# A change to a kernel

A Trainium2 kernel in Tile for eight cores. Each change is traced through the code before it is run; then its result is given, and at the end why.

## The inputs

From the reference program:

~~~python
kernel_name = 'mk_macaron_d1_jaxref_r4_d8c627'
~~~

The reference program's inputs, by name, type and shape, before any split over the cores:

~~~text
L0_attn_resid: bfloat16 [4, 1024, 512]
L0_attn_norm_w: bfloat16 [512]
L0_attn_W_skip: bfloat16 [512, 1024]
L0_attn_W_in: bfloat16 [512, 1024]
L0_attn_conv_w: bfloat16 [4, 1, 1024]
L0_attn_conv_b: bfloat16 [1024]
L0_attn_W_delta_1: bfloat16 [1024, 128]
L0_attn_W_delta_2: bfloat16 [128, 1024]
L0_attn_b_delta_2: bfloat16 [1024]
L0_attn_W_B: bfloat16 [1024, 16]
L0_attn_W_C: bfloat16 [1024, 16]
L0_attn_A_log: bfloat16 [1024, 16]
L0_attn_W_D: bfloat16 [1024]
L0_attn_W_out: bfloat16 [1024, 512]
L0_ffn_W_up: bfloat16 [2048, 512]
L0_ffn_W_gate: bfloat16 [2048, 512]
L0_ffn_W_down: bfloat16 [512, 2048]
~~~

## The kernel

This version passes the check below. Lines that stand in the diff are not repeated here, as marked.

~~~python
import numpy as np
import concourse.bass as bass
from concourse import mybir
bf = mybir.dt.bfloat16
f32 = mybir.dt.float32
A = mybir.AluOpType
AF = mybir.ActivationFunctionType
AX = mybir.AxisListType
RG = [list(range(8))]
AB = ("core_a", "core_b")
ABH = ("core_a", "core_b", "hbm")
# ... lines 12 to 17 stand in the diff
        "L0_attn_W_skip": (None, "hbm"),
        "L0_attn_W_in": (None, "hbm"),
        "L0_attn_conv_w": (None, None, "hbm"),
        "L0_attn_conv_b": ("hbm",),
        "L0_attn_W_delta_1": ("hbm", None),
        "L0_attn_W_delta_2": (None, "hbm"),
        "L0_attn_b_delta_2": ("hbm",),
        "L0_attn_W_B": ("hbm", None),
        "L0_attn_W_C": ("hbm", None),
        "L0_attn_A_log": ("hbm", None),
        "L0_attn_W_D": ("hbm",),
        "L0_attn_W_out": ("hbm", None),
        "L0_ffn_W_up": (ABH, None),
        "L0_ffn_W_gate": (ABH, None),
        "L0_ffn_W_down": (None, ABH),
    }
def kernel(tc, ins, outs):
    nc = tc.nc
    V, G, S, P = nc.vector, nc.gpsimd, nc.scalar, nc.tensor
    out = outs[0]
    sb = tc.sbuf_pool(name="const", bufs=1)
    with (
        tc.sbuf_pool(name="const", bufs=1) as cp,
        tc.sbuf_pool(name="work", bufs=2) as wp,
        tc.sbuf_pool(name="hp", bufs=3) as hp,
        tc.psum_pool(name="ps", bufs=4) as ps,
        tc.psum_pool(name="psb", bufs=3) as psb,
        tc.psum_pool(name="psy", bufs=1) as psy,
    ):
        def allgather(dst, src):
            with tc.collective(replica_groups=RG, shared_outs=[dst], sems=1) as cc:
                inc = cc.remote_dma_broadcast_einops(
                    dst, src, remote_sem=cc.sems[0], repeat="R p f -> S p R f")
                cc.wait_inc(cc.sems[0], inc, acquire=[dst])
        ta = wp.tile([128, 8, 512], bf, name="ta", tag="rv", bufs=2)
        tb = wp.tile([128, 8, 512], bf, name="tb", tag="rv", bufs=2)
        tq1 = wp.tile([128, 2048], bf, name="tq1", tag="dB", bufs=4)
        tq2 = wp.tile([128, 2048], bf, name="tq2", tag="dB", bufs=4)
        wu = ta[:, 0:2, :]
        wg = ta[:, 2:4, :]
        wd = ta[:, 4:6, :].rearrange("p a (b e) -> p (a b) e", e=256)
        junk = ta[:, 6:8, :].rearrange("p a d -> p (a d)")
        nc.sync.dma_start(out=wu, in_=ins["L0_ffn_W_up"].rearrange("(a p) d -> p a d", p=128))
        nc.scalar.dma_start(out=wg, in_=ins["L0_ffn_W_gate"].rearrange("(a p) d -> p a d", p=128))
        nc.sync.dma_start(out=wd, in_=ins["L0_ffn_W_down"].rearrange("(a p) e -> p a e", p=128))
        par_sp = nc.sync.partition_id() % 2
        xs = []
        resid = ins["L0_attn_resid"]
        for c, (st, L) in enumerate(CHUNKS):
            T = L // 2
            xc = cp.tile([128, 512], bf, name=f"x{c}")
            nc.sync.dma_start(
                out=xc[:], in_=resid[0, st:st + L, :].rearrange("(j t) d -> j t d", j=2)[bass.ds(par_sp, 1), :, :].rearrange("j t d -> (j t) d"))
            xs.append(xc)
        par_v = nc.vector.partition_id() % 2
        pb_v = (nc.vector.partition_id() // 2) * 2
        ident = cp.tile([128, 128], bf, name="ident")
        idn = nc.inline_tensor(np.eye(128, dtype=np.float32))
        nc.gpsimd.dma_start(out=ident[:], in_=idn[:])
        ones = cp.tile([128, 128], f32, name="ones")
        G.memset(ones[:], 1.0)
        negh = cp.tile([128, 1], f32, name="negh")
        G.memset(negh[:], -0.5)
        stats = cp.tile([128, 3], f32, name="stats")
        V.tensor_reduce(out=stats[:, 0:1], in_=wu.rearrange("p a d -> p (a d)"), op=A.add, axis=AX.X, apply_absolute_value=True)
        S.activation(junk, wg.rearrange("p a d -> p (a d)"), AF.Abs, accum_out=stats[:, 1:2])
        V.tensor_reduce(out=stats[:, 2:3], in_=wd.rearrange("p a d -> p (a d)"), op=A.add, axis=AX.X, apply_absolute_value=True)
        stall = cp.tile([128, 8, 3], f32, name="stall")
        allgather(stall[:], stats[:])
        raws = []
        for iw, (w, na, nb) in enumerate(((wu, 2, 4), (wg, 2, 4), (wd, 4, 2))):
            pt = ps.tile([128, 1024], bf, name="pt", tag="w")
            for b_ in range(nb):
                for a_ in range(na):
                    k_ = b_ * na + a_ if iw == 2 else a_ * nb + b_
                    P.transpose(pt[:, k_ * 128:(k_ + 1) * 128], w[:, a_, b_ * 128:(b_ + 1) * 128], ident[:])
            raw = tb[:, iw * 2:iw * 2 + 2, :].rearrange("p a d -> p (a d)")
            S.copy(raw, pt[:])
            raws.append(raw)
        pst = ps.tile([128, 24], f32, name="pst", tag="w")
        P.matmul(pst[:], ones[:], stall[:].rearrange("p r k -> p (r k)"), start=True, stop=True)
        tot = cp.tile([128, 3], f32, name="tot")
        V.tensor_reduce(out=tot[:], in_=pst[:].rearrange("p (r k) -> p k r", k=3), op=A.add, axis=AX.X)
        scl = cp.tile([128, 3], f32, name="scl")
        V.tensor_scalar(out=scl[:], in0=tot[:], scalar1=1.0 / (2048 * 512), scalar2=1e-8, op0=A.mult, op1=A.add)
        thr = cp.tile([128, 3], f32, name="thr")
        V.tensor_scalar(out=thr[:], in0=scl[:], scalar1=0.5, scalar2=None, op0=A.mult)
        nthr = cp.tile([128, 3], f32, name="nthr")
        V.tensor_scalar(out=nthr[:], in0=scl[:], scalar1=-0.5, scalar2=None, op0=A.mult)
        fs = cp.tile([128, 1], f32, name="fs")
        V.tensor_scalar(out=fs[:], in0=scl[:, 0:1], scalar1=scl[:, 1:2], scalar2=0.25, op0=A.mult, op1=A.mult)
        V.tensor_scalar(out=fs[:], in0=fs[:], scalar1=scl[:, 2:3], scalar2=None, op0=A.mult)
        q1 = tq1[:]
        q2 = tq2[:, 0:1024]
        wq1 = cp.tile([128, 2, 8, 1024], bf, name="wq1")
        wq2 = cp.tile([128, 8, 1024], bf, name="wq2")
        def quant(dst, src, tmp, k):
            V.tensor_scalar(out=tmp, in0=src, scalar1=nthr[:, k:k + 1], scalar2=None, op0=A.is_lt)
            V.scalar_tensor_tensor(out=dst, in0=src, scalar=thr[:, k:k + 1], in1=tmp, op0=A.is_gt, op1=A.subtract)
        for a_ in range(2):
            for k in range(2):
                quant(q1[:, a_ * 1024 + k * 512:a_ * 1024 + (k + 1) * 512], raws[k][:, a_ * 512:(a_ + 1) * 512],
                      (junk, tq2[:, 1024:2048])[k][:, a_ * 512:(a_ + 1) * 512], k)
            allgather(wq1[:, a_, :, :], q1[:, a_ * 1024:(a_ + 1) * 1024])
        quant(q2, raws[2], tb[:, 6:8, :].rearrange("p a d -> p (a d)"), 2)
        allgather(wq2[:], q2)
        vrow = wp.tile([8, 512], bf, name="vrow", tag="th")
        nc.scalar.dma_start(out=vrow[0:4, :], in_=ins["L0_attn_conv_w"].rearrange("k o e -> k (o e)"))
        nc.scalar.dma_start(out=vrow[4:5, :], in_=ins["L0_attn_conv_b"][:].unsqueeze(0))
        nc.scalar.dma_start(out=vrow[5:6, :], in_=ins["L0_attn_b_delta_2"][:].unsqueeze(0))
        nc.scalar.dma_start(out=vrow[6:7, :], in_=ins["L0_attn_W_D"][:].unsqueeze(0))
        nc.scalar.dma_start(out=vrow[7:8, :], in_=ins["L0_attn_norm_w"][:].unsqueeze(0))
        win = cp.tile([128, 4, 512], bf, name="win")
        wsk = cp.tile([128, 4, 512], bf, name="wsk")
        w1 = cp.tile([128, 4, 128], bf, name="w1")
        w2 = cp.tile([128, 512], bf, name="w2")
        wbc = cp.tile([128, 4, 32], bf, name="wbc")
        alog = cp.tile([128, 4, 16], bf, name="alog")
        wout = cp.tile([128, 4, 512], bf, name="wout")
        cbm = cp.tile([128, 512], bf, name="cbm")
        G.memset(cbm[:], 0.0)
        nc.scalar.dma_start(out=win[:], in_=ins["L0_attn_W_in"].rearrange("(a p) e -> p a e", p=128))
        nc.scalar.dma_start(out=wsk[:], in_=ins["L0_attn_W_skip"].rearrange("(a p) e -> p a e", p=128))
        nc.scalar.dma_start(out=w1[:], in_=ins["L0_attn_W_delta_1"].rearrange("(a p) e -> p a e", p=128))
        nc.scalar.dma_start(out=w2[:], in_=ins["L0_attn_W_delta_2"][:, :])
        nc.scalar.dma_start(out=wbc[:, :, 0:16], in_=ins["L0_attn_W_B"].rearrange("(a p) e -> p a e", p=128))
        nc.scalar.dma_start(out=wbc[:, :, 16:32], in_=ins["L0_attn_W_C"].rearrange("(a p) e -> p a e", p=128))
        nc.scalar.dma_start(out=alog[:], in_=ins["L0_attn_A_log"].rearrange("(a p) e -> p a e", p=128))
        nc.scalar.dma_start(out=wout[:], in_=ins["L0_attn_W_out"].rearrange("(a p) e -> p a e", p=128))
        nc.scalar.dma_start(out=cbm[0:1, :], in_=ins["L0_attn_conv_b"][:].unsqueeze(0))
        pv = ps.tile([128, 4, 8], bf, name="pv", tag="w")
        for a_ in range(4):
            P.transpose(pv[:, a_, :], vrow[:, a_ * 128:(a_ + 1) * 128], ident[0:8, 0:8])
        vt = cp.tile([128, 4, 8], f32, name="vt")
        V.tensor_copy(vt[:], pv[:])
        wD = cp.tile([128, 4], f32, name="wD")
        G.tensor_scalar(out=wD[:], in0=vt[:, :, 6], scalar1=0.5, scalar2=None, op0=A.mult)
        for a_ in range(4):
            G.tensor_scalar(out=win[:, a_, :], in0=win[:, a_, :], scalar1=vt[:, a_, 7:8], scalar2=None, op0=A.mult)
            G.tensor_scalar(out=wsk[:, a_, :], in0=wsk[:, a_, :], scalar1=vt[:, a_, 7:8], scalar2=None, op0=A.mult)
        G.tensor_scalar(out=w1[:], in0=w1[:], scalar1=0.5, scalar2=None, op0=A.mult)
        G.tensor_scalar(out=wbc[:, :, 0:16], in0=wbc[:, :, 0:16], scalar1=0.5, scalar2=None, op0=A.mult)
        G.tensor_scalar(out=wbc[:, :, 16:32], in0=wbc[:, :, 16:32], scalar1=0.25, scalar2=None, op0=A.mult)
        A3 = cp.tile([128, 4, 16], f32, name="A3")
        S.activation(A3[:], alog[:], AF.Exp)
        V.tensor_scalar(out=A3[:], in0=A3[:], scalar1=-1.0, scalar2=None, op0=A.mult)
        dgw = cp.tile([128, 4, 4, 128], bf, name="dgw")
        dgD = cp.tile([128, 4, 128], bf, name="dgD")
        for et in range(NE):
            for k in range(4):
                V.tensor_scalar(out=dgw[:, et, k, :], in0=ident[:], scalar1=vt[:, et, k:k + 1], scalar2=None, op0=A.mult)
            V.tensor_scalar(out=dgD[:, et, :], in0=ident[:], scalar1=wD[:, et:et + 1], scalar2=None, op0=A.mult)
        onesb = cp.tile([128, 256], bf, name="onesb")
        G.memset(onesb[:], 1.0)
        bcp = cp.tile([128, 2, 128], bf, name="bcp")
        G.memset(bcp[:], 0.0)
        NA = 4
        abuf = []
        for i in range(NA):
            at = cp.tile([128, 2, 256], f32, name=f"a{i}")
            G.memset(at[:], 0.0)
            abuf.append(at)
# ... lines 180 to 251 stand in the diff
            else:
                V.tensor_copy(xp[:, :, 0:4], state[c - 1]["xp"][:, :, L:L + 4])
            cs["xp"] = xp
            V.tensor_copy(
                xp[:, :, 4:L + 4].rearrange("p k (j t) -> p j k t", j=2),
                rv[:, bass.ds(pb_v, 2), :].rearrange("p j (k t) -> p j k t", k=4))
            yield
        def stB(c):
            st, L = CHUNKS[c]
            cs = state[c]
            xp = cs["xp"]
# ... lines 263 to 285 stand in the diff
            for et in range(NE):
                P.matmul(p1[:, 0:256], w1[:, et, :], xi[:, et, :], start=(et == 0), stop=(et == 3))
# ... lines 288 to 293 stand in the diff
            for h2 in range(2):
                pk = ps.tile([128, 2, L], f32, name="pk", tag="w")
                for e2 in range(2):
# ... lines 297 to 338 stand in the diff
                if c == 0:
                    for n in range(NS):
                        V.tensor_scalar(out=dB[j][:, n, :], in0=ident[:], scalar1=bcp[:, j, n:n + 1], scalar2=None, op0=A.mult)
                else:
# ... lines 343 to 406 stand in the diff
            yg = cs["yg"]
            rr = []
            for j in range(2):
                s3 = wp.tile([128, 512], bf, name="s3", tag="s3")
# ... lines 411 to 420 stand in the diff
            for j in range(2):
                V.tensor_tensor(out=tz[:, j:j + 1, :], in0=rr[j][:, bass.ds(pb_v, 1), :], in1=rr[j][:, bass.ds(pb_v + 1, 1), :], op=A.add)
            V.tensor_tensor(out=x2[:].unsqueeze(1), in0=cs["xy"][:].unsqueeze(1), in1=tz[:, bass.ds(par_v, 1), :], op=A.add)
            o = wp.tile([128, 512], bf, name="o", tag="o", bufs=1)
            yield from ffn(x2, o)
            r4 = wp.tile([128, 8, 512], bf, name="r4", tag="rv", bufs=2)
            allgather(r4[:], o[:])
# ... lines 428 to 458 stand in the diff
~~~

## The check

Each version is built for the chip and then run in the instruction-level simulator with its race detector on. The run must end, and the outputs must be finite and agree with the reference within bounds. A version can fail by a data race, a semaphore race, a deadlock, NaN or inf, wrong values, a read of memory that it has not written, or a refusal by the build. The simulator fills memory that was never written with NaN and refuses most reads of bytes that still belong to an earlier tile. Tile gives a tile its slot at its first write; tiles of one tag take their slots in the order in which the code first writes them, while other ready work may be reordered; a deadlock over slots is found when the kernel is built.

## Change 1, to the kernel above

~~~diff
--- before.py
+++ after.py
@@ -12,6 +12,7 @@
 CHUNKS = [(0, 256), (256, 256), (512, 256), (768, 256)]
 NE = 4
 NS = 16
+HID = 1
 def input_shard_spec():
     return {
         "L0_attn_resid": (AB, None, None),
@@ -180,72 +181,81 @@
         hst = cp.tile([128, 4, 16], bf, name="hst")
         sgu = cp.tile([128, 1], f32, name="sgu")
         V.tensor_scalar(out=sgu[:], in0=scl[:, 0:1], scalar1=0.5, scalar2=None, op0=A.mult)
-        def ln_stats(x, tag):
+        def norm(x, xn):
             bs = wp.tile([128, 6], f32, name="bs", tag="bs")
             V.bn_stats(bs[:], x)
             mv = wp.tile([128, 2], f32, name="mv", tag="mv")
             V.bn_aggr(mv[:], bs[:])
-            ve = wp.tile([128, 1], f32, name="ve", tag="ve")
-            G.tensor_scalar(out=ve[:], in0=mv[:, 1:2], scalar1=1e-5, scalar2=None, op0=A.add)
             r = wp.tile([128, 1], f32, name="r", tag="r")
-            G.tensor_tensor(out=r[:], in0=ve[:], in1=negh[:], op=A.pow)
+            V.tensor_scalar(out=r[:], in0=mv[:, 1:2], scalar1=1e-5, scalar2=-0.5, op0=A.add, op1=A.pow)
+            V.tensor_scalar(out=xn, in0=x, scalar1=mv[:, 0:1], scalar2=r[:], op0=A.subtract, op1=A.mult)
             return mv, r
         def transposed(xn, dst):
             pt = ps.tile([128, 4, 128], bf, name="ptx", tag="w")
             for k in range(4):
                 P.transpose(pt[:, k, :], xn[:, k * 128:(k + 1) * 128], ident[:])
+            yield
             S.copy(dst, pt[:].rearrange("p k t -> p (k t)"))
+            yield
         def ffn(x, res):
-            mv, r = ln_stats(x[:], "f")
             xn = wp.tile([128, 512], bf, name="xn", tag="xn")
-            V.tensor_scalar(out=xn[:], in0=x[:], scalar1=mv[:, 0:1], scalar2=r[:], op0=A.subtract, op1=A.mult)
+            norm(x[:], xn[:])
+            yield
             xT = wp.tile([128, 512], bf, name="xT", tag="xT")
-            transposed(xn, xT[:])
-            yield
-            hid = wp.tile([128, 16, 128], bf, name="hid", tag="hid", bufs=1)
-            for g in range(4):
-                pu = ps.tile([128, 512], f32, name="pu", tag="w")
-                pg = ps.tile([128, 512], f32, name="pg", tag="w")
-                for off, pp in ((0, pu), (512, pg)):
-                    for i in range(4):
-                        mt = g * 4 + i
-                        for dk in range(4):
-                            c0 = off + dk * 128
-                            P.matmul(pp[:, i * 128:(i + 1) * 128], wq1[:, mt // 8, mt % 8, c0:c0 + 128], xT[:, dk * 128:(dk + 1) * 128], start=(dk == 0), stop=(dk == 3))
-                th = wp.tile([128, 512], bf, name="th", tag="th")
-                S.activation(th[:], pu[:], AF.Tanh, scale=sgu[:])
+            yield from transposed(xn, xT[:])
+            hid = wp.tile([128, 16, 128], bf, name="hid", tag="hid", bufs=HID)
+            def mm(g, off, pp):
+                for i in range(4):
+                    mt = g * 4 + i
+                    for dk in range(4):
+                        c0 = off + dk * 128
+                        P.matmul(pp[:, i * 128:(i + 1) * 128], wq1[:, mt // 8, mt % 8, c0:c0 + 128], xT[:, dk * 128:(dk + 1) * 128], start=(dk == 0), stop=(dk == 3))
+            def combine(g, th, pu, pg):
                 vv = wp.tile([128, 512], bf, name="vv", tag="vv")
                 V.scalar_tensor_tensor(out=vv[:], in0=th[:], scalar=1.0, in1=pu[:], op0=A.add, op1=A.mult)
                 V.tensor_tensor(out=hid[:, g * 4:(g + 1) * 4, :].rearrange("p m t -> p (m t)"), in0=vv[:], in1=pg[:], op=A.mult)
-                yield
+            prev = None
+            for g in range(4):
+                if prev:
+                    combine(*prev)
+                pu = ps.tile([128, 512], f32, name="pu", tag="w")
+                mm(g, 0, pu)
+                yield
+                th = wp.tile([128, 512], bf, name="th", tag="th")
+                S.activation(th[:], pu[:], AF.Tanh, scale=sgu[:])
+                pg = ps.tile([128, 512], f32, name="pg", tag="w")
+                mm(g, 512, pg)
+                yield
+                prev = (g, th, pu, pg)
+            combine(*prev)
             pd = ps.tile([128, 512], f32, name="pd", tag="w")
             for mt in range(16):
                 P.matmul(pd[:], hid[:, mt, :], wq2[:, mt % 8, (mt // 8) * 512:(mt // 8 + 1) * 512], start=(mt == 0), stop=(mt == 15))
+                if mt % 4 == 3:
+                    yield
             V.scalar_tensor_tensor(out=res[:], in0=pd[:], scalar=fs[:], in1=x[:], op0=A.mult, op1=A.add)
-            yield
         state = {}
         def stA(c):
             st, L = CHUNKS[c]
             cs = state.setdefault(c, {})
             x1 = wp.tile([128, 512], f32, name="x1", tag="x1", bufs=4)
             yield from ffn(xs[c], x1)
-            mv, r1 = ln_stats(x1[:], "m")
-            q_ = wp.tile([128, 1], f32, name="q_", tag="q_")
-            G.tensor_tensor(out=q_[:], in0=r1[:], in1=r1[:], op=A.mult)
-            G.tensor_scalar(out=q_[:], in0=q_[:], scalar1=mv[:, 1:2], scalar2=1e-5, op0=A.mult, op1=A.add)
-            r2 = wp.tile([128, 1], f32, name="r2", tag="r2")
-            G.tensor_tensor(out=r2[:], in0=q_[:], in1=negh[:], op=A.pow)
             ln = wp.tile([128, 512], bf, name="ln", tag="ln", bufs=1)
-            V.tensor_scalar(out=ln[:], in0=x1[:], scalar1=mv[:, 0:1], scalar2=r1[:], op0=A.subtract, op1=A.mult)
+            mv, r1 = norm(x1[:], ln[:])
+            q_ = wp.tile([128, 2], f32, name="q_", tag="q_")
+            V.tensor_scalar(out=q_[:, 0:1], in0=mv[:, 1:2], scalar1=r1[:], scalar2=r1[:], op0=A.mult, op1=A.mult)
+            V.tensor_scalar(out=q_[:, 1:2], in0=q_[:, 0:1], scalar1=1e-5, scalar2=-0.5, op0=A.add, op1=A.pow)
             xr = wp.tile([128, 512], bf, name="xr", tag="xn")
-            V.tensor_scalar(out=xr[:], in0=ln[:], scalar1=r2[:], scalar2=None, op0=A.mult)
-            xy = x1
-            G.tensor_tensor(out=xy[:], in0=x1[:], in1=ln[:], op=A.add)
-            cs["xy"] = xy
+            V.tensor_scalar(out=xr[:], in0=ln[:], scalar1=q_[:, 1:2], scalar2=None, op0=A.mult)
+            G.tensor_tensor(out=x1[:], in0=x1[:], in1=ln[:], op=A.add)
+            cs["xy"] = x1
+            yield
             s1 = wp.tile([128, 512], bf, name="s1", tag="s1")
-            transposed(xr, s1[:])
+            yield from transposed(xr, s1[:])
             rv = wp.tile([128, 8, 512], bf, name="rv", tag="rv", bufs=2)
             allgather(rv[:], s1[:])
+            yield
+            yield
             xp = wp.tile([128, 4, L + 4], bf, name="xp", tag="xp")
             if c == 0:
                 V.memset(xp[:, :, 0:4], 0.0)
@@ -263,23 +273,36 @@
             xi = wp.tile([128, 4, L], bf, name="xi", tag="xi")
             sk = wp.tile([128, 4, L], bf, name="sk", tag="sk")
             cs["sk"], cs["xi"] = sk, xi
-            for et in range(NE):
+            def silu2(dst, pp, name):
+                fl = pp[:].rearrange("p a l -> p (a l)")
+                th = wp.tile([128, 512], bf, name=name, tag="th")
+                S.activation(th[:], fl, AF.Tanh, scale=0.5)
+                yield
+                V.scalar_tensor_tensor(out=dst.rearrange("p a l -> p (a l)"), in0=th[:], scalar=1.0, in1=fl, op0=A.add, op1=A.mult)
+            def inproj(et):
                 px = ps.tile([128, L + 4], f32, name="px", tag="w")
                 for dk in range(4):
                     P.matmul(px[:], win[:, dk, et * 128:(et + 1) * 128], xp[:, dk, :], start=(dk == 0), stop=(dk == 3))
-                xe = wp.tile([128, L + 4], bf, name="xe", tag="xe")
-                S.copy(xe[:], px[:])
-                if et % 2 == 0:
-                    pc = ps.tile([128, 2, L], f32, name="pc", tag="w")
+                return px
+            def conv(et, pc, xe):
                 o = pc[:, et % 2, :]
                 P.matmul(o, cbm[:, et * 128:(et + 1) * 128], onesb[:, 0:L], start=True, stop=False)
                 for k in range(4):
                     P.matmul(o, dgw[:, et, k, :], xe[:, k + 1:k + 1 + L], start=False, stop=(k == 3))
+            px, pend, pc = inproj(0), None, None
+            yield
+            for et in range(NE):
+                xe = wp.tile([128, L + 4], bf, name="xe", tag="xe")
+                S.copy(xe[:], px[:])
+                if et + 1 < NE:
+                    px = inproj(et + 1)
+                yield
+                if et % 2 == 0:
+                    pc = ps.tile([128, 2, L], f32, name="pc", tag="w")
+                conv(et, pc, xe)
                 if et % 2 == 1:
-                    th = wp.tile([128, 512], bf, name="thc", tag="th")
-                    fl = pc[:].rearrange("p a l -> p (a l)")
-                    S.activation(th[:], fl, AF.Tanh, scale=0.5)
-                    V.scalar_tensor_tensor(out=xi[:, et - 1:et + 1, :].rearrange("p a l -> p (a l)"), in0=th[:], scalar=1.0, in1=fl, op0=A.add, op1=A.mult)
+                    yield
+                    yield from silu2(xi[:, et - 1:et + 1, :], pc, "thc")
             yield
             s2 = wp.tile([128, 320], bf, name="s2", tag="s2")
             p1 = ps.tile([128, 320], f32, name="p1", tag="w")
@@ -288,6 +311,7 @@
             for j in range(2):
                 for et in range(NE):
                     P.matmul(p1[:, 256 + j * 32:288 + j * 32], xi[:, et, j * 128:(j + 1) * 128], wbc[:, et, :], start=(et == 0), stop=(et == 3))
+            yield
             S.copy(s2[:], p1[:])
             r2v = wp.tile([128, 8, 320], bf, name="r2v", tag="rv", bufs=2)
             allgather(r2v[:], s2[:])
@@ -297,42 +321,24 @@
                     et = h2 * 2 + e2
                     for dk in range(4):
                         P.matmul(pk[:, e2, :], wsk[:, dk, et * 128:(et + 1) * 128], xp[:, dk, 4:], start=(dk == 0), stop=(dk == 3))
-                th = wp.tile([128, 512], bf, name="thk", tag="th")
-                fl = pk[:].rearrange("p a l -> p (a l)")
-                S.activation(th[:], fl, AF.Tanh, scale=0.5)
-                V.scalar_tensor_tensor(out=sk[:, h2 * 2:h2 * 2 + 2, :].rearrange("p a l -> p (a l)"), in0=th[:], scalar=1.0, in1=fl, op0=A.add, op1=A.mult)
-            yield
-            pair = r2v[:, bass.ds(pb_v, 2), :]
+                yield
+                yield from silu2(sk[:, h2 * 2:h2 * 2 + 2, :], pk, "thk")
+            yield
             d1 = wp.tile([128, 256], bf, name="d1", tag="d1")
             V.tensor_tensor(out=d1[:].unsqueeze(1), in0=r2v[:, bass.ds(pb_v, 1), 0:256], in1=r2v[:, bass.ds(pb_v + 1, 1), 0:256], op=A.add)
             V.tensor_tensor(out=bcp[:, :, 0:32].unsqueeze(1), in0=r2v[:, bass.ds(pb_v, 1), 256:320].rearrange("p r (j n) -> p r j n", j=2),
                             in1=r2v[:, bass.ds(pb_v + 1, 1), 256:320].rearrange("p r (j n) -> p r j n", j=2), op=A.add)
-            sa = wp.tile([128, 4, L], f32, name="sa", tag="sa", bufs=1)
-            dl = wp.tile([128, 4, L], f32, name="dl", tag="dl")
+            yield
+            pzs = []
             for h2 in range(2):
                 pz = ps.tile([128, 2, L], f32, name="pz", tag="w")
                 for e2 in range(2):
                     et = h2 * 2 + e2
                     P.matmul(pz[:, e2, :], w2[:, et * 128:(et + 1) * 128], d1[:], start=True, stop=True)
-                for e2 in range(2):
-                    et = h2 * 2 + e2
-                    S.activation(sa[:, et, :], pz[:, e2, :], AF.Abs, bias=vt[:, et, 5:6])
-                    S.activation(dl[:, et, :], pz[:, e2, :], AF.Relu, bias=vt[:, et, 5:6])
-            S.activation(sa[:], sa[:], AF.Exp, scale=-1.0)
-            S.activation(sa[:], sa[:], AF.Ln, bias=1.0)
-            E_ = V if c == 0 else G
-            E_.tensor_tensor(out=dl[:], in0=dl[:], in1=sa[:], op=A.add)
-            u = wp.tile([128, 4, L], bf, name="u", tag="u", bufs=1)
-            E_.tensor_tensor(out=u[:], in0=dl[:], in1=xi[:], op=A.mult)
-            cs["dl"] = dl
-            yield
-            uT = wp.tile([128, 2, 512], bf, name="uT", tag="uT")
-            pt = ps.tile([128, 2, 512], bf, name="ptu", tag="w")
-            for j in range(2):
-                for et in range(NE):
-                    P.transpose(pt[:, j, et * 128:(et + 1) * 128], u[:, et, j * 128:(j + 1) * 128], ident[:])
-            S.copy(uT[:], pt[:])
-            cs["uT"] = uT
+                pzs.append(pz)
+            pct = ps.tile([128, 256], bf, name="pct", tag="w")
+            for j in range(2):
+                P.transpose(pct[:, j * 128:(j + 1) * 128], bcp[:, j, :], ident[:])
             dB = []
             for j in range(2):
                 dB.append(wp.tile([128, 16, 128], bf, name="dB", tag="dB", bufs=4))
@@ -343,64 +349,116 @@
                     G.tensor_tensor(out=dB[j][:], in0=ident[:].unsqueeze(1).broadcast_to([128, NS, 128]),
                                     in1=bcp[:, j, 0:NS].unsqueeze(2).broadcast_to([128, NS, 128]), op=A.mult)
             cs["dB"] = dB
-            pct = ps.tile([128, 256], bf, name="pct", tag="w")
-            for j in range(2):
-                P.transpose(pct[:, j * 128:(j + 1) * 128], bcp[:, j, :], ident[:])
+            yield
             ct = wp.tile([128, 256], bf, name="ct", tag="ct", bufs=1)
             S.copy(ct[:], pct[:])
+            sa = wp.tile([128, 4, L], f32, name="sa", tag="sa", bufs=1)
+            dl = wp.tile([128, 4, L], f32, name="dl", tag="dl")
+            for et in range(NE):
+                pz = pzs[et // 2]
+                S.activation(sa[:, et, :], pz[:, et % 2, :], AF.Abs, bias=vt[:, et, 5:6])
+                S.activation(dl[:, et, :], pz[:, et % 2, :], AF.Relu, bias=vt[:, et, 5:6])
+            yield
+            S.activation(sa[:], sa[:], AF.Exp, scale=-1.0)
+            S.activation(sa[:], sa[:], AF.Ln, bias=1.0)
             cr = []
-            for n2 in range(8):
+            def cmm(n2):
                 if n2 % 4 == 0:
                     cr.append(wp.tile([128, 8, L], bf, name="cr", tag="cr", bufs=4))
                 pr = ps.tile([128, 2, L], f32, name="pr", tag="w")
                 for k in range(2):
                     n = 16 + n2 * 2 + k
                     P.matmul(pr[:, k, :], ident[:, n:n + 1].broadcast_to([128, 128]), ct[:], start=True, stop=True)
+                return n2, pr
+            def cev(n2, pr):
                 S.copy(cr[n2 // 4][:, n2 % 4 * 2:n2 % 4 * 2 + 2, :], pr[:])
-            cs["cr"] = cr
+            pr = cmm(0)
+            yield
+            V.tensor_tensor(out=dl[:], in0=dl[:], in1=sa[:], op=A.add)
+            u = wp.tile([128, 4, L], bf, name="u", tag="u", bufs=1)
+            V.tensor_tensor(out=u[:], in0=dl[:], in1=xi[:], op=A.mult)
+            cs["dl"] = dl
+            cev(*pr)
+            pr = cmm(1)
+            yield
+            uT = wp.tile([128, 2, 512], bf, name="uT", tag="uT")
+            pt = ps.tile([128, 2, 512], bf, name="ptu", tag="w")
+            for j in range(2):
+                for et in range(NE):
+                    P.transpose(pt[:, j, et * 128:(et + 1) * 128], u[:, et, j * 128:(j + 1) * 128], ident[:])
+            cev(*pr)
+            pr = cmm(2)
             if c > 0:
                 e0 = wp.tile([128, 4, 16], f32, name="e0", tag="e0", bufs=1)
-                G.tensor_tensor(out=e0[:], in0=A3[:], in1=dl[:, :, 0:1].broadcast_to([128, 4, 16]), op=A.mult)
-                S.activation(e0[:], e0[:], AF.Exp)
+                V.tensor_tensor(out=e0[:], in0=A3[:], in1=dl[:, :, 0:1].broadcast_to([128, 4, 16]), op=A.mult)
                 cs["e0"] = e0
             yield
-        def scan(c):
-            st, L = CHUNKS[c]
+            S.copy(uT[:], pt[:])
+            cs["uT"] = uT
+            cs["cr"] = cr
+            for n2 in range(3, 8):
+                cev(*pr)
+                pr = cmm(n2)
+                if n2 == 3 and c > 0:
+                    S.activation(e0[:], e0[:], AF.Exp)
+                yield
+            cev(*pr)
+            yield
+        NCH = len(CHUNKS)
+        items = [(c, et, q, s) for c in range(NCH) for et in range(NE) for q in range(4) for s in range(2)]
+        live = {}
+        cur = {}
+        def prep(i):
+            c, et, q, s = items[i]
+            L = CHUNKS[c][1]
             cs = state[c]
-            dl, uT, dB, cr = cs["dl"], cs["uT"], cs["dB"], cs["cr"]
-            yg = wp.tile([128, 4, L], bf, name="yg", tag="yg", bufs=1)
-            ia = 0
-            for et in range(NE):
-                py = psy.tile([128, L], f32, name="py", tag="y")
-                P.matmul(py[:], dgD[:, et, :], cs["xi"][:, et, :], start=True, stop=False)
-                if c > 0:
-                    v0 = wp.tile([128, 16], bf, name="v0", tag="v0")
-                    G.tensor_tensor(out=v0[:], in0=cs["e0"][:, et, :], in1=hst[:, et, :], op=A.mult)
-                for q in range(4):
-                    h = hp.tile([128, 4, L], bf, name="h", tag="h")
-                    for s in range(2):
-                        n0 = q * 4 + s * 2
-                        ub = psb.tile([128, 2, L], f32, name="ub", tag="ub")
-                        for j in range(2):
-                            P.matmul(ub[:, :, j * 128:(j + 1) * 128], uT[:, j, et * 128:(et + 1) * 128], dB[j][:, n0:n0 + 2, :], start=True, stop=(j == 1 or c == 0))
-                            if j == 0 and c > 0:
-                                P.matmul(ub[:, :, 0:1], ident[:], v0[:, n0:n0 + 2].unsqueeze(2), start=False, stop=True)
-                        at = abuf[ia % NA]
-                        ia += 1
-                        for k in range(2):
-                            S.activation(at[:, k, 1:L], dl[:, et, 1:L], AF.Exp, scale=A3[:, et, n0 + k:n0 + k + 1])
-                        V.tensor_tensor_scan(h[:, s * 2:s * 2 + 2, :].rearrange("p n l -> p (n l)"), at[:].rearrange("p n l -> p (n l)"),
-                                             ub[:].rearrange("p n l -> p (n l)"), 0.0, op0=A.mult, op1=A.add)
-                    if c < len(CHUNKS) - 1:
-                        G.tensor_copy(hst[:, et, q * 4:q * 4 + 4].unsqueeze(2), h[:, :, L - 1:L])
-                    hc = hp.tile([128, 4, L], bf, name="hc", tag="hc")
-                    eng = V if q == 3 else G
-                    eng.tensor_tensor(out=hc[:], in0=h[:], in1=cr[q // 2][:, q % 2 * 4:q % 2 * 4 + 4, :], op=A.mult)
-                    for k in range(4):
-                        P.matmul(py[:], ident[:], hc[:, k, :], start=False, stop=(q == 3 and k == 3))
-                    yield
-                V.tensor_tensor(out=yg[:, et, :], in0=py[:], in1=cs["sk"][:, et, :], op=A.mult)
-            cs["yg"] = yg
+            if c > 0 and q == 0 and s == 0:
+                v0 = wp.tile([128, 16], bf, name="v0", tag="v0")
+                V.tensor_tensor(out=v0[:], in0=cs["e0"][:, et, :], in1=hst[:, et, :], op=A.mult)
+                cs["v0"] = v0
+            n0 = q * 4 + s * 2
+            ub = psb.tile([128, 2, L], f32, name="ub", tag="ub")
+            for j in range(2):
+                P.matmul(ub[:, :, j * 128:(j + 1) * 128], cs["uT"][:, j, et * 128:(et + 1) * 128], cs["dB"][j][:, n0:n0 + 2, :], start=True, stop=(j == 1 or c == 0))
+                if j == 0 and c > 0:
+                    P.matmul(ub[:, :, 0:1], ident[:], cs["v0"][:, n0:n0 + 2].unsqueeze(2), start=False, stop=True)
+            at = abuf[i % NA]
+            for k in range(2):
+                S.activation(at[:, k, 1:L], cs["dl"][:, et, 1:L], AF.Exp, scale=A3[:, et, n0 + k:n0 + k + 1])
+            live[i] = (at, ub)
+        def accum(i):
+            c, et, q, s = items[i]
+            cs = state[c]
+            L = CHUNKS[c][1]
+            if q == 0:
+                cs["py"] = psy.tile([128, L], f32, name="py", tag="y")
+                P.matmul(cs["py"][:], dgD[:, et, :], cs["xi"][:, et, :], start=True, stop=False)
+            hc = live.pop(("hc", i))
+            for k in range(4):
+                P.matmul(cs["py"][:], ident[:], hc[:, k, :], start=False, stop=(q == 3 and k == 3))
+        def gate(i):
+            c, et, q, s = items[i]
+            cs = state[c]
+            if et == 0:
+                cs["yg"] = wp.tile([128, 4, CHUNKS[c][1]], bf, name="yg", tag="yg", bufs=1)
+            V.tensor_tensor(out=cs["yg"][:, et, :], in0=cs["py"][:], in1=cs["sk"][:, et, :], op=A.mult)
+        def scan(i):
+            c, et, q, s = items[i]
+            cs = state[c]
+            L = CHUNKS[c][1]
+            at, ub = live.pop(i)
+            if s == 0:
+                cur["h"] = hp.tile([128, 4, L], bf, name="h", tag="h")
+            h = cur["h"]
+            V.tensor_tensor_scan(h[:, s * 2:s * 2 + 2, :].rearrange("p n l -> p (n l)"), at[:].rearrange("p n l -> p (n l)"),
+                                 ub[:].rearrange("p n l -> p (n l)"), 0.0, op0=A.mult, op1=A.add)
+            if s == 1:
+                if c < NCH - 1:
+                    S.copy(hst[:, et, q * 4:q * 4 + 4].unsqueeze(2), h[:, :, L - 1:L])
+                hc = hp.tile([128, 4, L], bf, name="hc", tag="hc")
+                eng = V if q == 3 else G
+                eng.tensor_tensor(out=hc[:], in0=h[:], in1=cs["cr"][q // 2][:, q % 2 * 4:q % 2 * 4 + 4, :], op=A.mult)
+                live[("hc", i)] = hc
         def post(c):
             st, L = CHUNKS[c]
             cs = state[c]
@@ -411,10 +469,13 @@
                 po = ps.tile([128, 512], f32, name="po", tag="w")
                 for et in range(NE):
                     P.matmul(po[:], yg[:, et, j * 128:(j + 1) * 128], wout[:, et, :], start=(et == 0), stop=(et == 3))
+                yield
                 S.activation(s3[:], po[:], AF.Copy, scale=0.5)
                 r3 = wp.tile([128, 8, 512], bf, name="r3", tag="rv", bufs=2)
                 allgather(r3[:], s3[:])
                 rr.append(r3)
+            yield
+            yield
             yield
             x2 = cs["xy"]
             tz = wp.tile([128, 2, 512], bf, name="tz", tag="tz", bufs=1)
@@ -428,31 +489,41 @@
             for b in range(4):
                 nc.sync.dma_start(out=out[b, st:st + L, :].rearrange("(j t) d -> t j d", j=2), in_=r4[:, 2 * b:2 * b + 2, :])
             yield
-        def drain(g):
-            for _ in g:
-                pass
-        NCH = len(CHUNKS)
-        A_N, B_N, POST_N = 7, 4, 8
-        def chain(*gs):
+        done = object()
+        def run(*gs):
+            gs = list(gs)
+            while gs:
+                gs = [g for g in gs if next(g, done) is not done]
+        def then(*gs):
             for g in gs:
                 yield from g
-        def weave(main, nmain, sides):
-            side, n, acc = chain(*[g for g, _ in sides]), sum(k for _, k in sides), 0.0
-            for _ in main:
-                acc += n / nmain
-                while acc >= 1.0:
-                    acc -= 1.0
-                    next(side, None)
-            drain(side)
-        drain(stA(0))
-        weave(stB(0), B_N, [(stA(1), A_N)])
-        for c in range(NCH):
-            sides = []
-            if c + 1 < NCH:
-                sides.append((stB(c + 1), B_N))
-            if c > 0:
-                sides.append((post(c - 1), POST_N))
-            if c + 2 < NCH:
-                sides.append((stA(c + 2), A_N))
-            weave(scan(c), 15, sides)
-        drain(post(NCH - 1))
+        E = mybir.EngineType
+        with tc.manual_schedule(engines={E.PE, E.Activation, E.DVE}):
+            run(stA(0))
+            run(stB(0), stA(1))
+            prep(0)
+            prep(1)
+            PER = 2 * 4 * NE
+            LAG = 2
+            sideF = then(stA(2), stA(3), *[post(c) for c in range(NCH - 1)])
+            sideB = None
+            for i, (c, et, q, s) in enumerate(items):
+                if i % PER == 0 and c + 1 < NCH:
+                    sideB = stB(c + 1)
+                if i % PER == PER - 2 and i + 2 < len(items):
+                    run(sideB)
+                if i + 2 < len(items):
+                    prep(i + 2)
+                scan(i)
+                k = i - LAG
+                if k >= 0 and items[k][3] == 1:
+                    accum(k)
+                if k >= 1 and items[k - 1][2:] == (3, 1):
+                    gate(k - 1)
+                next(sideB, None)
+                next(sideF, None)
+            n = len(items)
+            accum(n - 1)
+            gate(n - 1)
+            run(sideF)
+            run(post(NCH - 1))
~~~

### Trace

1. The diff, hunk by hunk.
 - `HID = 1` sets the bufs of tag "hid".
 - `ln_stats` becomes `norm`: tags bs, mv, r; the power moves from GpSimd to VectorE.
 - `transposed` becomes a generator with two yields.
 - `ffn` is split into `mm` and `combine`: PSUM tag "w" (4 slots), tags th, vv, hid.
 - `stA` gets more yields and a two-column `q_`.
 - `stB` is split into short pieces: `inproj`, `conv`, `silu2`, `pzs`, `pct`, `cmm`/`cev`.
 - `scan(c)` becomes `prep`, `scan`, `accum`, `gate` over 128 `items`: psb "ub" (3), psy "y" (1), hp "h" and "hc" (3), "yg" (1).
 - `post` gets more yields.
 - The driver becomes `run`, `then` and a loop under `tc.manual_schedule(engines={E.PE, E.Activation, E.DVE})`.

2. `norm` on VectorE: does the power read the right values? `mv[:, 1:2]` plus 1e-5, raised to -0.5, gives 1/sqrt(var+eps), as the two GpSimd lines did. `q_[:, 0:1]` is var·r·r and `q_[:, 1:2]` is (that+1e-5)^-0.5, equal to the old `r2`. Both columns are written before `xr` reads column 1. The arithmetic agrees.

3. `ffn`: does `combine` read the right group? `prev = (g, th, pu, pg)` is taken at the end of trip g and consumed at the start of trip g+1; the last goes after the loop. For g=0 nothing is consumed; for g=3, `combine` fills `hid[:, 12:16]`, and `pd` then reads all 16 blocks. At most two "w" slots are held by one ffn when `combine` runs, and they are free before the next `pu`. This closes.

4. `inproj`/`conv`: `px` for et+1 is made after `S.copy(xe, px)` of et, so `conv(et, pc, xe)` uses its own `xe`. `pc` is new at et 0 and 2, written in both halves, and read by `silu2` after et 1 and 3. `pend` is unused. This closes.

5. Scan indices. PER = 2·4·4 = 32, so `items[0..31]` is chunk 0, `items[32..63]` chunk 1. `prep(i+2)` runs before `scan(i)`, so up to three "ub" tiles are live against 3 slots: at i=0, tiles 0, 1, 2. At i=1 tile 3 takes the slot of tile 0, whose reader `scan(0)` is traced before it. `abuf[i % 4]` is likewise reused only after its scan. `accum(k)` for k=1 runs at i=3 and pops `("hc", 1)`, stored at i=1. These counts close.

6. `py` has one slot. `gate(7)` runs where k-1=7, so k=8 and i=10; the next `py` comes in `accum(9)` at i=11. The reader is traced before the new tile, so within the scan alone this order works.

7. `next(sideB, None)`: `sideB` is set to `stB(1)` at i=0 before any `next`. At i=30, 62, 94 `run(sideB)` drains it before `prep(i+2)` needs the next chunk's `uT`. At i=126 the guard `i + 2 < len(items)` is false. This closes.

8. "yg" has `bufs=1`. Question: is chunk 0's `yg` read by `post(0)` before chunk 1's `yg` is first written? The write: `gate` makes a new tile when `et == 0`, which for chunk 1 is item 32+7 = 39; k-1=39 gives k=40, i=42. The read: `post(0)` is third in `sideF = then(stA(2), stA(3), ...)`, advanced once per i.

9. Yields of one `stA`: in `ffn`, 1 after `norm`, 2 in `transposed`, 4·2 = 8 in the group loop, 4 in the `pd` loop, 15 in all. Then 1 after `cs["xy"]`, 2 in the second `transposed`, 2 after the allgather, and 1 at the end. The total is 21. So calls i=0..20 stop in `stA(2)`, calls 21..41 in `stA(3)`, and call 42 enters `post(0)`.

10. At i=42 the loop traces `gate(39)` first and `next(sideF, None)` after it. That call issues only the j=0 product `P.matmul(po[:], yg[:, et, j * 128:...], ...)` and yields. The j=1 product is traced at i=43. Thus both readers of the old `yg` come after the first write of the new one.

11. Can the readers run anyway, since they sit on TensorE and the writer on VectorE? The j=0 product may. At i=43 the loop traces `accum(41)` before `next(sideF, None)`; `items[41]` is (1, 1, 0, 1), so q=0 and a new `py` is made in the one-slot psy pool. Its first matmul waits until the previous `py` is released, which needs `gate(39)`'s read. `gate(39)` waits for the `yg` slot, which needs the j=1 matmuls of `post(0)`. Those stand behind `accum(41)` in the order that `manual_schedule` names for PE. The cycle is `gate(39)` → j=1 `po` matmul → `accum(41)` → `gate(39)`.

12. Does anything release chunk 0's `yg` earlier? Its accessors are the four gates of chunk 0 (the last is `gate(31)`, i=34) and the two `po` groups. No line calls `post(0)` before `sideF` reaches it; the driver lines are all printed. The old driver finished `scan(c)` together with `post(c - 1)` in the same weave, and wrote its own `yg` progressively too, but its scheduler was not held to a fixed order on these engines.

13. The remaining place, `post`: two "rv" gathers `r3` fill two slots and are read before `r4`, but `sideB`'s `r2v` can interleave on the same tag. This is at most another slot hazard of the same kind, later than i=42.

14. Weighing: the arithmetic and most slot orders hold. The one-slot `yg` is certain on the order written: the new chunk's first write is traced before the old chunk's last reads, and `py` closes the loop on PE. The forecast is a cycle over slots found when the kernel is built.

Verdict before the run: it deadlocks (chance of passing: 5 in 100).

### Result

The version deadlocked.

~~~text
concourse.bass_interp.DeadlockException: Deadlock detected!
Tile yg_2099 (needed by I-2100, InstTensorTensor from kernel.py::444) is waiting for a slot of tag 'yg' (without tag= or offset=, a tile's tag is its name) of pool 'work' (bufs=1); all of that tag's slots are held by yg_1277.
Tile py_2131 (needed by I-2132, InstMatmult from kernel.py::435) is waiting for a slot of tag 'y' of pool 'psy' (bufs=1); all of that tag's slots are held by py_1952.
If the tiles on a line above must be live at the same time, raise bufs= for their tag or give some of them another tag.
Core 0, ins I-2127, InstTensorScalarPtr from kernel.py::453 deadlocked waiting for instruction I-2100, InstTensorTensor from kernel.py::444 to start in instruction I-2127
Core 0, ins I-2128, InstTensorCopy from kernel.py::457 deadlocked waiting for instruction I-2127, InstTensorScalarPtr from kernel.py::453 to complete in instruction I-2128
Core 0, ins I-2130, InstTensorTensor from kernel.py::460 deadlocked waiting for instruction I-2127, InstTensorScalarPtr from kernel.py::453 to complete in instruction I-2130
Core 0, ins I-2133, InstMatmult from kernel.py::438 deadlocked waiting for instruction I-2132, InstMatmult from kernel.py::435 to start in instruction I-2133
Core 0, ins I-2134, InstMatmult from kernel.py::438 deadlocked waiting for instruction I-2133, InstMatmult from kernel.py::438 to start in instruction I-2134
Core 0, ins I-2135, InstMatmult from kernel.py::438 deadlocked waiting for instruction I-2134, InstMatmult from kernel.py::438 to start in instruction I-2135
Core 0, ins I-2137, InstTensorCopy from kernel.py::315 deadlocked waiting for instruction I-2128, InstTensorCopy from kernel.py::457 to start in instruction I-2137
Core 0, ins I-2141, InstRemoteDMABroadcastHostgenTriggerAnt from kernel.py::50 deadlocked waiting for instruction I-2137, InstTensorCopy from kernel.py::315 to complete in instruction I-2141
Core 0, ins I-2142, InstRemoteWaitInc from kernels/tile_own_d22fc9c0d
~~~

## Trying a fix

Steps 8, 10 and 11 found it: yg_2099 wants the slot held by yg_1277 and py_2131 that of py_1952, through `gate(39)` and `accum(41)`. Starting `post(0)` after `gate(31)`, at i=34, supplies the reads by i=35. Other slips: `post(1)` at 63 precedes `gate(63)` at 66; `e0` at 53 precedes its reader at 54.

~~~diff
--- before.py
+++ after.py
@@ -389,8 +389,4 @@
             cev(*pr)
             pr = cmm(2)
-            if c > 0:
-                e0 = wp.tile([128, 4, 16], f32, name="e0", tag="e0", bufs=1)
-                V.tensor_tensor(out=e0[:], in0=A3[:], in1=dl[:, :, 0:1].broadcast_to([128, 4, 16]), op=A.mult)
-                cs["e0"] = e0
             yield
             S.copy(uT[:], pt[:])
@@ -401,4 +397,7 @@
                 pr = cmm(n2)
                 if n2 == 3 and c > 0:
+                    e0 = wp.tile([128, 4, 16], f32, name="e0", tag="e0", bufs=1)
+                    V.tensor_tensor(out=e0[:], in0=A3[:], in1=dl[:, :, 0:1].broadcast_to([128, 4, 16]), op=A.mult)
+                    cs["e0"] = e0
                     S.activation(e0[:], e0[:], AF.Exp)
                 yield
@@ -506,5 +505,6 @@
             PER = 2 * 4 * NE
             LAG = 2
-            sideF = then(stA(2), stA(3), *[post(c) for c in range(NCH - 1)])
+            sideF = then(stA(2), stA(3))
+            sideP = then()
             sideB = None
             for i, (c, et, q, s) in enumerate(items):
@@ -521,9 +521,12 @@
                 if k >= 1 and items[k - 1][2:] == (3, 1):
                     gate(k - 1)
+                    if items[k - 1][1] == NE - 1:
+                        sideP = then(sideP, post(items[k - 1][0]))
                 next(sideB, None)
                 next(sideF, None)
+                next(sideP, None)
             n = len(items)
             accum(n - 1)
             gate(n - 1)
-            run(sideF)
+            run(sideP)
             run(post(NCH - 1))
~~~

Each `post(c)` now starts at i=34, 66 or 98, after all four gates and before the next `yg` at 42, 74 or 106. `e0` is written at i=54 after `prep(56)` has read the old one. No tile grows. The new risk is three side streams on tag "w": four are live at i=34, five are asked for at i=49, and the ACT copy of `pct` frees one at i=50. The two "rv" slots also suffice in this order. Chance of passing: 77 in 100.

The patched version stopped with an error in the simulator.

~~~text
concourse.bass_interp.WorkerFailure: Worker process crashed during simulation: 1 (exit code 1), 2 (exit code 1), 3 (exit code 1), 4 (exit code 1), 5 (exit code 1), 6 (exit code 1), 7 (exit code 1), 8 (exit code 1)
Worker 1 raised NotImplementedError: DVE TensorScalarPtr wait:S[DVE_88]>=4 out=[dt.float32@r_309_set:[[1, 128], [1, 1]]] in=[dt.float32@mv_307_set+1:[[2, 128], [1, 1]], 0.00001, -0.5] op0=AluOpType.add reverse0=False op1=AluOpType.pow reverse1=False apply_transpose=False is_tensor_scalar_addr=False is_scalar_tensor_tensor=False is_tensor_tensor_scan=False negate_second_output=False  update:S[DVE_88]++1 layer=timed_kernel: pow has no VectorE implementation on trn2 (neuron-cc rejects it); use GpSimd
(The other workers' errors are in this exception's `raised`, and on stderr.)
~~~

### A second try, on top of the first

The run shows that the first fault is gone: the build named no slot of `yg` or `y`, and the simulation began. A second fault, hidden by that deadlock, shows now. Worker 1 stops at a DVE TensorScalarPtr that writes `r` from `mv` with 0.00001 and -0.5, op0 add and op1 pow; the message says that `pow` has no VectorE implementation on trn2. The line is the one in `norm`, which the change moved from GpSimd to VectorE. `stA` has the same slip: `q_[:, 1:2]` also ends in `op1=A.pow` on `V`. Step 2 checked only the arithmetic. A repair can run both powers on GpSimd. The add and then `tensor_tensor` with `negh` is the form that the passing version ran; done in place, it needs no `ve` or `r2` tile.

~~~diff
--- before.py
+++ after.py
@@ -188,5 +188,6 @@
             V.bn_aggr(mv[:], bs[:])
             r = wp.tile([128, 1], f32, name="r", tag="r")
-            V.tensor_scalar(out=r[:], in0=mv[:, 1:2], scalar1=1e-5, scalar2=-0.5, op0=A.add, op1=A.pow)
+            G.tensor_scalar(out=r[:], in0=mv[:, 1:2], scalar1=1e-5, scalar2=None, op0=A.add)
+            G.tensor_tensor(out=r[:], in0=r[:], in1=negh[:], op=A.pow)
             V.tensor_scalar(out=xn, in0=x, scalar1=mv[:, 0:1], scalar2=r[:], op0=A.subtract, op1=A.mult)
             return mv, r
@@ -245,5 +246,6 @@
             q_ = wp.tile([128, 2], f32, name="q_", tag="q_")
             V.tensor_scalar(out=q_[:, 0:1], in0=mv[:, 1:2], scalar1=r1[:], scalar2=r1[:], op0=A.mult, op1=A.mult)
-            V.tensor_scalar(out=q_[:, 1:2], in0=q_[:, 0:1], scalar1=1e-5, scalar2=-0.5, op0=A.add, op1=A.pow)
+            G.tensor_scalar(out=q_[:, 1:2], in0=q_[:, 0:1], scalar1=1e-5, scalar2=None, op0=A.add)
+            G.tensor_tensor(out=q_[:, 1:2], in0=q_[:, 1:2], in1=negh[:], op=A.pow)
             xr = wp.tile([128, 512], bf, name="xr", tag="xn")
             V.tensor_scalar(out=xr[:], in0=ln[:], scalar1=q_[:, 1:2], scalar2=None, op0=A.mult)
~~~

No printed `pow` is left on VectorE, and the two GpSimd operations give the same values as before. No tile is added, so space and slots stay. Each power puts GpSimd between two VectorE operations, but every dependency still points backwards in the traced order, so no cycle follows. What remains is what the simulator had not yet reached: the chunk hand-overs, `e0`, the overlapping gathers and the final numbers. These were recounted and hold. Chance of passing: 82 in 100.

The patched version passed the check.

The run confirms that both powers work on GpSimd and that the patched kernel passes, though not on a chip. The patch cures the faults and gives up the power on VectorE. The later `e0` and the early `post` were not tested alone. The last forecast's "every dependency still points backwards" is false: at i=49 `pg` waits for a "w" slot that `S.copy(ct[:], pct[:])` frees at i=50, harmlessly.

## Why change 1 failed

The rule for slots: where engines follow the written order, the last reader of a slot's old tile may not stand behind work that waits for the new tile's first write. It comes from giving a slot at the first write and from `tc.manual_schedule` over TensorE, Activation and VectorE. Before the change the scheduler was free to reorder the reads around the write.

The same rule covers `e0`, with one slot: chunk 2's write at i=53 stood on VectorE before the `v0` product at i=54, which reads chunk 1's tile.

`post(1)` falls under another rule: a reader traced before its producer's write takes no dependency on it.

The power falls under a third: an operation has to exist on the engine that is named for it. The kernel before the change ran both powers on GpSimd.

On a chip. The build stops while the instructions are being ordered, so no program exists and nothing reaches a chip.

The trace in hindsight. The forecast was right, and steps 8 to 11 decided it. Recounts agree: 21 yields per `stA`, `gate(39)` at i=42, `accum(41)` at i=43. Step 12 rests on an inference about the old scheduler. Step 13 leaves a doubt over `rv`. `r2v` of `stB(2)` comes at i=43 and is read at i=48, the two `r3` come at i=43 and i=44 and are read at i=47. That asks for three tiles of two slots, but the first `tz` sum frees one `r3` before the second sum needs the other, so the count alone proves no cycle. The patched version removes this crowding, but not all of it: at i=39 the `rv` gather of `stA(3)` asks for a slot while both `r3` of `post(0)` still wait for their `tz` sums, which are traced later in the same trip and do not wait for that gather.

The trace missed three things. `post(1)` enters at i=63, before `gate(63)` at i=66. The one slot of `e0` is asked for one trip before its last reader. Step 2 compared the arithmetic of the power and did not ask whether VectorE has it.

To carry over. When a kernel's engines are put under a manual order, count generator yields and check for each tag, whatever its number of slots, that the reads that must free a slot do not stand, through an engine's order or a dependency, behind the work that waits for that slot. Writing the old tile's last reader before the new tile's first write is the simple way to secure this, but a later reader does no harm when it can run without that write. Also check that a consumer generator cannot start before its producer's last write. When an operation moves to another engine, check that the engine has it.
